# Filler matmuls on TensorE in its idle stretches across setup, the first layer, the batch-norm phase, attention and the LSTM tail

A Trainium2 kernel in raw Bass, reviewed for correctness before it was run.

## The reference

~~~python
import numpy as np
import jax
import jax.numpy as jnp
def _softmax(x, axis=-1):
    return jax.nn.softmax(x, axis=axis)
def _gelu(x):
    return jax.nn.gelu(x, approximate=True)
def _silu(x):
    return jax.nn.silu(x)
def _sigmoid(x):
    return jax.nn.sigmoid(x)
def _layernorm(x, axis=-1, eps=1e-05):
    m = jnp.mean(x, axis=axis, keepdims=True)
    v = jnp.var(x, axis=axis, keepdims=True)
    return (x - m) / jnp.sqrt(v + eps)
def _scatter_add(tgt, idx, src, axis=0):
    return tgt.at[idx].add(src)
def _segment_sum(src, seg, n):
    return jax.ops.segment_sum(src, seg, n)
kernel_name = 'mk_adj_resnorm_d4_adj_r2_0f46ea'
def setup_inputs(seed: int=0):
    np.random.seed(seed)
    _w = jnp.asarray
    def _rec_inputs():
        import jax
        import jax.numpy as jnp
        _gk = jax.random.key(seed)
        x = -0.0003929 + 0.9999 * jax.random.normal(jax.random.fold_in(_gk, 1), (32, 256, 128), jnp.float32)
        _a = jax.random.bernoulli(jax.random.fold_in(_gk, 2), 0.015625, (256, 256))
        _a = jnp.logical_or(_a, jnp.swapaxes(_a, -1, -2))
        _a = jnp.logical_or(_a, jnp.eye(256, dtype=bool))
        _af = _a.astype(jnp.float32)
        _af = _af / jnp.maximum(_af.sum(-1, keepdims=True), 1.0)
        adj = _af
        return (x, adj)
    x, adj = _rec_inputs()
    def _L0_gnn_setup():
        import jax, jax.numpy as jnp
        import numpy as np
        B, N, D = (128, 256, 128)
        def _make_adj(k):
            a = jax.random.uniform(k, (N, N), dtype=jnp.float32)
            mask = (jax.random.uniform(jax.random.fold_in(k, 1), (N, N)) < 4.0 / N).astype(jnp.float32)
            a = a * mask
            return a / (a.sum(axis=1, keepdims=True) + 1e-08)
        key = jax.random.key(seed)
        ks = jax.random.split(key, 8)
        x = jax.random.normal(ks[0], (B, N, D), dtype=jnp.float32)
        adj_in = _make_adj(ks[1])
        adj_out = _make_adj(ks[2])
        bias_in = jax.random.normal(ks[3], (N, D), dtype=jnp.float32) * 0.02
        bias_out = jax.random.normal(ks[4], (N, D), dtype=jnp.float32) * 0.02
        gate_w_in = jax.random.normal(ks[5], (D, 1), dtype=jnp.float32) * 0.02
        gate_b_in = jnp.zeros((N, 1), dtype=jnp.float32)
        gate_w_out = jax.random.normal(ks[6], (D, 1), dtype=jnp.float32) * 0.02
        gate_b_out = jnp.zeros((N, 1), dtype=jnp.float32)
        loop_gate = jax.random.normal(ks[7], (D, 1), dtype=jnp.float32) * 0.02
        return {'x': x, 'adj_in': adj_in, 'adj_out': adj_out, 'bias_in': bias_in, 'bias_out': bias_out, 'gate_w_in': gate_w_in, 'gate_b_in': gate_b_in, 'gate_w_out': gate_w_out, 'gate_b_out': gate_b_out, 'loop_gate': loop_gate}
    _L0_gnn_all = _L0_gnn_setup()
    _L0_gnn_in = {k: v for k, v in _L0_gnn_all.items() if k in ('bias_in', 'bias_out', 'gate_w_in', 'gate_b_in', 'gate_w_out', 'gate_b_out', 'loop_gate')}
    del _L0_gnn_all
    def _L1_gnn_setup():
        import jax, jax.numpy as jnp
        import numpy as np
        EPS = 1e-05
        def _batchnorm(x, gamma, beta):
            mu = jnp.mean(x, axis=0)
            var = jnp.var(x, axis=0)
            return (x - mu) * jax.lax.rsqrt(var + EPS) * gamma + beta
        key = jax.random.key(seed)
        ks = jax.random.split(key, 4)
        b, n, d, h, o = (32, 1024, 128, 256, 128)
        features = jax.random.normal(ks[0], (b, n, d), dtype=jnp.float32)
        A = jax.random.uniform(ks[1], (n, n), dtype=jnp.float32)
        lim1 = float(np.sqrt(6.0 / (d + h)))
        W1 = jax.random.uniform(ks[2], (h, d), minval=-lim1, maxval=lim1, dtype=jnp.float32)
        b1 = jnp.zeros((h,), jnp.float32)
        lim2 = float(np.sqrt(6.0 / (h + o)))
        W2 = jax.random.uniform(ks[3], (o, h), minval=-lim2, maxval=lim2, dtype=jnp.float32)
        b2 = jnp.zeros((o,), jnp.float32)
        g1 = jnp.ones((h,), jnp.float32)
        be1 = jnp.zeros((h,), jnp.float32)
        g2 = jnp.ones((o,), jnp.float32)
        be2 = jnp.zeros((o,), jnp.float32)
        return {'features': features, 'A': A, 'W1': W1, 'b1': b1, 'g1': g1, 'be1': be1, 'W2': W2, 'b2': b2, 'g2': g2, 'be2': be2}
    _L1_gnn_all = _L1_gnn_setup()
    _L1_gnn_in = {k: v for k, v in _L1_gnn_all.items() if k in ('W1', 'b1', 'g1', 'be1', 'W2', 'b2', 'g2', 'be2')}
    del _L1_gnn_all
    def _L2_gnn_setup():
        import jax, jax.numpy as jnp
        import numpy as np
        ALPHA = 0.2
        key = jax.random.key(seed)
        k1, k2, k3, k4 = jax.random.split(key, 4)
        B, N, Fin, Fout = (8, 1024, 128, 128)
        h = jax.random.normal(k1, (B, N, Fin), dtype=jnp.float32)
        adj = jax.random.randint(k2, (N, N), 0, 2).astype(jnp.float32)
        adj = jnp.maximum(adj, jnp.eye(N, dtype=jnp.float32))
        def xavier(k, shape, gain=1.414):
            fan_in, fan_out = (shape[0], shape[1])
            a = gain * np.sqrt(6.0 / (fan_in + fan_out))
            return jax.random.uniform(k, shape, dtype=jnp.float32, minval=-a, maxval=a)
        W = xavier(k3, (Fin, Fout))
        a = xavier(k4, (2 * Fout, 1))
        return {'h': h, 'adj_matrix': adj, 'W': W, 'a': a}
    _L2_gnn_all = _L2_gnn_setup()
    _L2_gnn_in = {k: v for k, v in _L2_gnn_all.items() if k in ('W', 'a')}
    del _L2_gnn_all
    def _L3_gnn_setup():
        import jax, jax.numpy as jnp
        import numpy as np
        B, T, D, H = (64, 1024, 128, 128)
        MAX_SKIP = 4
        def _lstm_last(Wih, Whh, bih, bhh, xs):
            N, _, Hd = xs.shape
            bias = bih + bhh
            def step(carry, x_t):
                h, c = carry
                g = x_t @ Wih.T + h @ Whh.T + bias
                i, f, gg, o = jnp.split(g, 4, axis=-1)
                c = jax.nn.sigmoid(f) * c + jax.nn.sigmoid(i) * jnp.tanh(gg)
                h = jax.nn.sigmoid(o) * jnp.tanh(c)
                return ((h, c), None)
            init = (jnp.zeros((N, Hd), xs.dtype), jnp.zeros((N, Hd), xs.dtype))
            (h_last, _), _ = jax.lax.scan(step, init, jnp.swapaxes(xs, 0, 1))
            return h_last
        key = jax.random.key(seed)
        ks = jax.random.split(key, 8)
        s = 0.05
        x = jax.random.normal(ks[0], (B, T, D), jnp.float32)
        adj = jax.random.uniform(ks[1], (T, T), jnp.float32) / T
        Wg0 = jax.random.normal(ks[2], (D, H), jnp.float32) * s
        bg0 = jnp.zeros((H,), jnp.float32)
        Wg1 = jax.random.normal(ks[3], (H, H), jnp.float32) * s
        bg1 = jnp.zeros((H,), jnp.float32)
        Wih = jax.random.normal(ks[4], (MAX_SKIP, 4 * H, H), jnp.float32) * s
        Whh = jax.random.normal(ks[5], (MAX_SKIP, 4 * H, H), jnp.float32) * s
        bih = jax.random.normal(ks[6], (MAX_SKIP, 4 * H), jnp.float32) * s
        bhh = jax.random.normal(ks[7], (MAX_SKIP, 4 * H), jnp.float32) * s
        return dict(x=x, adj=adj, Wg0=Wg0, bg0=bg0, Wg1=Wg1, bg1=bg1, Wih=Wih, Whh=Whh, bih=bih, bhh=bhh)
    _L3_gnn_all = _L3_gnn_setup()
    _L3_gnn_in = {k: v for k, v in _L3_gnn_all.items() if k in ('Wg0', 'bg0', 'Wg1', 'bg1', 'Wih', 'Whh', 'bih', 'bhh')}
    del _L3_gnn_all
    return {'x': x, 'adj': adj, 'L0_gnn_bias_in': _L0_gnn_in['bias_in'], 'L0_gnn_bias_out': _L0_gnn_in['bias_out'], 'L0_gnn_gate_w_in': _L0_gnn_in['gate_w_in'], 'L0_gnn_gate_b_in': _L0_gnn_in['gate_b_in'], 'L0_gnn_gate_w_out': _L0_gnn_in['gate_w_out'], 'L0_gnn_gate_b_out': _L0_gnn_in['gate_b_out'], 'L0_gnn_loop_gate': _L0_gnn_in['loop_gate'], 'L1_gnn_W1': _L1_gnn_in['W1'], 'L1_gnn_b1': _L1_gnn_in['b1'], 'L1_gnn_g1': _L1_gnn_in['g1'], 'L1_gnn_be1': _L1_gnn_in['be1'], 'L1_gnn_W2': _L1_gnn_in['W2'], 'L1_gnn_b2': _L1_gnn_in['b2'], 'L1_gnn_g2': _L1_gnn_in['g2'], 'L1_gnn_be2': _L1_gnn_in['be2'], 'L2_gnn_W': _L2_gnn_in['W'], 'L2_gnn_a': _L2_gnn_in['a'], 'L3_gnn_Wg0': _L3_gnn_in['Wg0'], 'L3_gnn_bg0': _L3_gnn_in['bg0'], 'L3_gnn_Wg1': _L3_gnn_in['Wg1'], 'L3_gnn_bg1': _L3_gnn_in['bg1'], 'L3_gnn_Wih': _L3_gnn_in['Wih'], 'L3_gnn_Whh': _L3_gnn_in['Whh'], 'L3_gnn_bih': _L3_gnn_in['bih'], 'L3_gnn_bhh': _L3_gnn_in['bhh']}
def reference(x, adj, L0_gnn_bias_in, L0_gnn_bias_out, L0_gnn_gate_w_in, L0_gnn_gate_b_in, L0_gnn_gate_w_out, L0_gnn_gate_b_out, L0_gnn_loop_gate, L1_gnn_W1, L1_gnn_b1, L1_gnn_g1, L1_gnn_be1, L1_gnn_W2, L1_gnn_b2, L1_gnn_g2, L1_gnn_be2, L2_gnn_W, L2_gnn_a, L3_gnn_Wg0, L3_gnn_bg0, L3_gnn_Wg1, L3_gnn_bg1, L3_gnn_Wih, L3_gnn_Whh, L3_gnn_bih, L3_gnn_bhh):
    import jax
    import jax.numpy as jnp
    def _L0_gnn_ref(x, adj_in, adj_out, bias_in, bias_out, gate_w_in, gate_b_in, gate_w_out, gate_b_out, loop_gate):
        import jax, jax.numpy as jnp
        import numpy as np
        B, N, D = (128, 256, 128)
        def _make_adj(k):
            a = jax.random.uniform(k, (N, N), dtype=jnp.float32)
            mask = (jax.random.uniform(jax.random.fold_in(k, 1), (N, N)) < 4.0 / N).astype(jnp.float32)
            a = a * mask
            return a / (a.sum(axis=1, keepdims=True) + 1e-08)
        msg_in = (jnp.einsum('nm,bmd->bnd', adj_in, x) + bias_in) * jax.nn.sigmoid(x @ gate_w_in + gate_b_in)
        msg_out = (jnp.einsum('nm,bmd->bnd', adj_out, x) + bias_out) * jax.nn.sigmoid(x @ gate_w_out + gate_b_out)
        msg_loop = x * jax.nn.sigmoid(x @ loop_gate)
        return jax.nn.relu(msg_in + msg_out + msg_loop)
    def _L1_gnn_ref(features, A, W1, b1, g1, be1, W2, b2, g2, be2):
        import jax, jax.numpy as jnp
        import numpy as np
        EPS = 1e-05
        def _batchnorm(x, gamma, beta):
            mu = jnp.mean(x, axis=0)
            var = jnp.var(x, axis=0)
            return (x - mu) * jax.lax.rsqrt(var + EPS) * gamma + beta
        b, n, d = features.shape
        A_norm = A + jnp.eye(n, dtype=A.dtype)
        deg = jnp.sum(A_norm, axis=0) + jnp.sum(A_norm, axis=1) - jnp.diagonal(A_norm)
        dinv = jax.lax.rsqrt(deg)
        A_hat = A_norm * dinv[:, None] * dinv[None, :]
        agg = jnp.einsum('nm,bmd->bnd', A_hat, features)
        x = agg.reshape(-1, d)
        h = jax.nn.relu(_batchnorm(x @ W1.T + b1, g1, be1))
        out = h @ W2.T + b2
        out = _batchnorm(out, g2, be2)
        return out.reshape(b, n, -1)
    def _L2_gnn_ref(h, adj_matrix, W, a):
        import jax, jax.numpy as jnp
        import numpy as np
        ALPHA = 0.2
        Fout = W.shape[1]
        Wh = jnp.einsum('bnf,fo->bno', h, W)
        a1, a2 = (a[:Fout, 0], a[Fout:, 0])
        s1 = Wh @ a1
        s2 = Wh @ a2
        e = s1[:, :, None] + s2[:, None, :]
        e = jnp.where(e >= 0, e, ALPHA * e)
        e = jnp.where(adj_matrix[None] == 0, -jnp.inf, e)
        attention = jax.nn.softmax(e, axis=-1)
        h_prime = jnp.einsum('bij,bjo->bio', attention, Wh)
        return h_prime
    def _L3_gnn_ref(x, adj, Wg0, bg0, Wg1, bg1, Wih, Whh, bih, bhh):
        import jax, jax.numpy as jnp
        import numpy as np
        B, T, D, H = (64, 1024, 128, 128)
        MAX_SKIP = 4
        def _lstm_last(Wih, Whh, bih, bhh, xs):
            N, _, Hd = xs.shape
            bias = bih + bhh
            def step(carry, x_t):
                h, c = carry
                g = x_t @ Wih.T + h @ Whh.T + bias
                i, f, gg, o = jnp.split(g, 4, axis=-1)
                c = jax.nn.sigmoid(f) * c + jax.nn.sigmoid(i) * jnp.tanh(gg)
                h = jax.nn.sigmoid(o) * jnp.tanh(c)
                return ((h, c), None)
            init = (jnp.zeros((N, Hd), xs.dtype), jnp.zeros((N, Hd), xs.dtype))
            (h_last, _), _ = jax.lax.scan(step, init, jnp.swapaxes(xs, 0, 1))
            return h_last
        h = jax.nn.relu(jnp.einsum('ts,bsh->bth', adj, x @ Wg0 + bg0))
        h = jax.nn.relu(jnp.einsum('ts,bsh->bth', adj, h @ Wg1 + bg1))
        Bv, Tv, Hd = h.shape
        for p in range(1, MAX_SKIP + 1):
            nw = Tv // p
            wins = h[:, :nw * p, :].reshape(Bv * nw, p, Hd)
            last = _lstm_last(Wih[p - 1], Whh[p - 1], bih[p - 1], bhh[p - 1], wins)
            idx = jnp.arange(nw) * p + (p - 1)
            h = h.at[:, idx, :].set(last.reshape(Bv, nw, Hd))
        return h
    x = _layernorm(x + _L0_gnn_ref(x, adj, adj, L0_gnn_bias_in, L0_gnn_bias_out, L0_gnn_gate_w_in, L0_gnn_gate_b_in, L0_gnn_gate_w_out, L0_gnn_gate_b_out, L0_gnn_loop_gate), axis=-1)
    x = _layernorm(x + _L1_gnn_ref(x, adj, L1_gnn_W1, L1_gnn_b1, L1_gnn_g1, L1_gnn_be1, L1_gnn_W2, L1_gnn_b2, L1_gnn_g2, L1_gnn_be2), axis=-1)
    x = _layernorm(x + _L2_gnn_ref(x, adj, L2_gnn_W, L2_gnn_a), axis=-1)
    x = _layernorm(x + _L3_gnn_ref(x, adj, L3_gnn_Wg0, L3_gnn_bg0, L3_gnn_Wg1, L3_gnn_bg1, L3_gnn_Wih, L3_gnn_Whh, L3_gnn_bih, L3_gnn_bhh), axis=-1)
    return x
_drawn_inputs = setup_inputs
def setup_inputs(seed=0):
    import zlib
    import numpy as np
    out = dict(_drawn_inputs(seed))
    spreads = {'L0_gnn_gate_b_in': (0.0, 0.8),
     'L0_gnn_gate_b_out': (0.0, 0.8),
     'L1_gnn_b1': (0.0, 0.8),
     'L1_gnn_g1': (1.0, 0.2),
     'L1_gnn_be1': (0.0, 0.1),
     'L1_gnn_b2': (0.0, 0.8),
     'L1_gnn_g2': (1.0, 0.2),
     'L1_gnn_be2': (0.0, 0.1),
     'L3_gnn_bg0': (0.0, 0.8),
     'L3_gnn_bg1': (0.0, 0.8)}
    factors = {'L0_gnn_bias_in': 8.0,
     'L0_gnn_bias_out': 8.0,
     'L0_gnn_gate_w_in': 4.631,
     'L0_gnn_gate_w_out': 5.154,
     'L0_gnn_loop_gate': 3.483,
     'L3_gnn_Wg0': 8.0,
     'L3_gnn_Wg1': 8.0,
     'L3_gnn_Wih': 7.008,
     'L3_gnn_Whh': 8.0,
     'L3_gnn_bih': 2.851,
     'L3_gnn_bhh': 2.907}
    for name, (base, spread) in spreads.items():
        noise = np.random.default_rng([zlib.crc32(name.encode()), seed]).standard_normal(out[name].shape)
        drawn = base * np.exp(spread * noise) if base else spread * noise
        out[name] = jnp.asarray(drawn.astype(out[name].dtype))
    for name, factor in factors.items():
        out[name] = (out[name] * factor).astype(out[name].dtype)
    return out
~~~

## The kernel before

This version passed the check below.

Parts that the change does not touch are left out, as marked.

~~~python
from collections import namedtuple
from contextlib import ExitStack
import concourse.bass as bass
import numpy as np
from concourse import mybir
from concourse.alu_op_type import AluOpType as ALU
F32 = mybir.dt.float32
ACT = mybir.ActivationFunctionType
AX = mybir.AxisListType
P = 128
BATCH, NODES, FEAT = 32, 256, 128
NC = NODES // P
GB = 4
GROUPS = BATCH // GB
TILES = NC * GB
COLS = GB * NODES
HID = 256
HC = HID // P
BANK = 512
SKIPS = 4
NX = 4
EPS = 1e-5
SLOPE = 0.2
MASKED = -1e30
STEPS = [(1, 0, 0, NODES // 2), (1, 0, NODES // 2, NODES // 2)]
for _p in range(2, SKIPS + 1):
    STEPS += [(_p, _s, 0, NODES // _p) for _s in range(_p)]
NSTEP = len(STEPS)
I, F, G, O = range(4)
def gates_of(k):
    return [I, G, O] if STEPS[k][1] == 0 else [I, G, F, O]
GATE_AT = {}
# ... lines 33 to 35 left out
NGATE = len(GATE_AT)
FORGETS = [sum(STEPS[j][1] > 0 for j in range(k)) for k in range(NSTEP + 1)]
LAST_BEFORE = {p: max(k for k in range(NSTEP) if STEPS[k][0] < p) for p in range(2, SKIPS + 1)}
EARLY = {}
# ... lines 40 to 43 left out
NEARLY = _at
LATER = {}
# ... lines 46 to 50 left out
NLATER = _at
Front = namedtuple("Front", "PA PB AB X2 X2T MS E1 E2 WH Z Z2 kk1 kk2 MX ZM MM EB S4 RD")
def build(nc, x, xt, adj, early_in, later_in, lstm_w, out):
    ctx = ExitStack()
    with ctx:
        def sb(name, shape):
            return ctx.enter_context(nc.sbuf_tensor(name, [P] + shape, F32))
        def sem(name):
            return ctx.enter_context(nc.semaphore(name))
        def reach(eng, s, n):
            if isinstance(n, int) and n <= 0:
                return
            eng.wait_ge(s, n)
        X1 = sb("X1", [GROUPS, TILES * P])
        HB = sb("HB", [HC, GROUPS * COLS])
# ... lines 66 to 68 left out
        HS = late[:, 3, 0:2 * BANK].rearrange("p (k n) -> p k n", k=2)
        ZF = late[:, 3, 2 * BANK:4 * BANK]
        AN = late[:, 0, 0:BANK].rearrange("p (c n) -> p c n", c=NC)
        DGS = late[:, 2, 0:P]
        four = sb("four", [NX, TILES * P])
        XIN = four
        Z2 = four[:, 0]
        OUT = four[:, 2:4]
        one_a = sb("one_a", [COLS])
        one_b = sb("one_b", [COLS])
        AG = S0T = one_b
        one_c = sb("one_c", [COLS])
        U = one_c
        one_d = sb("one_d", [COLS])
        H0T = one_d
        V = [one_d, one_a]
        Z = sb("Z", [TILES * P])
        X2 = sb("X2", [TILES * P])
        Y = sb("Y", [TILES * P])
        V2 = Y
        WH = sb("WH", [TILES, P + 2])
        HT = sb("HT", [2, COLS])
        raw = sb("raw", [8, BANK])
        raw_f = raw[:]
        XT = raw[:].rearrange("p (k r) n -> p k (r n)", k=NX)
        TG = [raw_f[:, q, :] for q in range(4)]
        TC, CA, CF, CELL = (raw_f[:, 4 + q, :] for q in range(4))
        WT = sb("WT", [2, SKIPS * 4, P])
        ident = sb("ident", [P])
        AD = sb("AD", [2, NC, NODES])
        ADJ, ADJT = AD[:, 0], AD[:, 1]
        AHT = sb("AHT", [NC, NODES])
        SUMS = sb("SUMS", [NODES])
        ones = sb("ones", [P])
        NEG = sb("NEG", [NC, NODES])
        early = sb("early", [NEARLY])
# ... lines 105 to 111 left out
        GW = first("GW")
        GBI = first("GBI")
        BIO = first("BIO").rearrange("p (k c d) -> p k c d", k=2, c=NC)
        AR, WTR, W1T, WX = rest("AR"), rest("WTR"), rest("W1T"), rest("WX")
        W2T = rest("W2T").rearrange("p (c d) -> p c d", c=HC)
        WG = rest("WG").rearrange("p (k d) -> p k d", k=2)
        BG1 = rest("BG1")
        WA2 = sb("WA2", [P])
        BL = sb("BL", [SKIPS, 4])
# ... lines 121 to 123 left out
        GZ = sb("GZ", [TILES, 4])
        GT = sb("GT", [TILES, 4])
        GG = [sb(f"GG{k}", [TILES, 4]) for k in range(2)]
        GS = [sb(f"GS{k}", [TILES]) for k in range(2)]
        ST1 = sb("ST1", [HC, GROUPS * 2, 6])
        ST2 = sb("ST2", [GROUPS * 2, 6])
        BN = sb("BN", [8, HC])
        BNM = sb("BNM", [HC, 2])
        STL = [sb(f"STL{k}", [TILES, 6]) for k in range(3)]
        SUM = [sb(f"SUM{k}", [TILES, 2]) for k in range(3)]
        DIF = [sb(f"DIF{k}", [TILES]) for k in range(3)]
        SQD = [sb(f"SQD{k}", [TILES]) for k in range(3)]
        MEAN = [sb(f"MEAN{k}", [TILES]) for k in range(3)]
        VAR = [sb(f"VAR{k}", [TILES]) for k in range(3)]
        RSD = [sb(f"RSD{k}", [TILES]) for k in range(3)]
        OFF = [sb(f"OFF{k}", [TILES]) for k in range(3)]
        MX, ZM, MM, EB, S4, RD = ([sb(f"{n}{k}", [TILES]) for k in range(2)] for n in ("MX", "ZM", "MM", "EB", "S4", "RD"))
        PA = ctx.enter_context(nc.psum_tensor("PA", [P, 2 * BANK], F32))
        PB = ctx.enter_context(nc.psum_tensor("PB", [P, 2 * BANK], F32))
        QQ = ctx.enter_context(nc.psum_tensor("QQ", [P, 4 * BANK], F32))
        Q = [QQ[:, k * BANK:(k + 1) * BANK] for k in range(4)]
        def banks(a, b):
            return [b[:, 0:BANK], b[:, BANK:], a[:, 0:BANK], a[:, BANK:]]
        def tiles(buf, n):
            return buf.rearrange("p (t n) -> p t n", n=n)
        QA, QB = QQ[:, 0:2 * BANK], QQ[:, 2 * BANK:]
        spare = raw[:].rearrange("p k n -> p (k n)")
        flat = four[:].rearrange("p k n -> p (k n)")
        fronts = [
            Front(PA, PB, banks(PA, PB), X2, one_a, MS, E1, E2, WH, Z, Z2, 0, 1, MX[0], ZM[0], MM[0], EB[0], S4[0], RD[0]),
            Front(QA, QB, banks(QA, QB), spare[:, 0:COLS], one_c, tiles(spare[:, COLS:3 * COLS], NODES),
                  tiles(late[:, 3, :], NODES), tiles(HT[:].rearrange("p k n -> p (k n)"), NODES),
# ... lines 156 to 161 left out
        (adj_in, early_ok, later_ok, lstm_in, sent0, sent1,
         ident0, ident_ok, exponent_ok, zero_ok, masks_ok) = (sem(n) for n in (
             "adj_in", "early_ok", "later_ok", "lstm_in", "sent0", "sent1", "ident0", "ident_ok", "exponent_ok", "zero_ok", "masks_ok"))
        x_in = [sem(f"x_in{k}") for k in range(NX)]
        xt_in = [sem(f"xt_in{k}") for k in range(NX)]
# ... lines 167 to 178 left out
        (yt_ok, y_ps, z1_ok, x2t_ps, x2t_ok, s2_ps, wh_ps, wh_ok, max_ok, s4_ok, eb_a, eb_b, eb_ok, lin_ok, exps_ok,
         e_ok, et_ps, pt_ok, att_ps, rd_ok, z2_ok, sp_ps, sp_ok, y0_ps, y0_ok, h0_ok, y1_ps,
         y1_ok, h1_ps, h1_ok, ht_ps, zf_ok) = (sem(n) for n in (
             "yt_ok", "y_ps", "z1_ok", "x2t_ps", "x2t_ok", "s2_ps", "wh_ps", "wh_ok", "max_ok", "s4_ok", "eb_a",
             "eb_b", "eb_ok", "lin_ok", "exps_ok", "e_ok", "et_ps", "pt_ok", "att_ps", "rd_ok", "z2_ok", "sp_ps",
             "sp_ok", "y0_ps", "y0_ok", "h0_ok", "y1_ps", "y1_ok", "h1_ps", "h1_ok", "ht_ps",
             "zf_ok"))
        g_ps, g_ok, ca_ok, cf_ok, cell_ok, tc_ok, h_ok = (
# ... lines 187 to 196 left out
        ORDER = [(c, b) for c in range(NC) for b in range(GB)]
# ... lines 198 to 207 left out
        def by_batch(buf):
            return buf.rearrange("p (n b) -> p b n", b=GB)
        def pairs(run, first, count):
            assert count % 2 == 0
            return first, count // 2, run
        def upto(n):
            return min(n, GROUPS)
# ... lines 215 to 249 left out
        def _(pool):
# ... lines 251 to 258 left out
            def rstd(k, kk, g):
                pool.wait_ge(ln[k]["var"], g + 1)
                pool.tensor_tensor(RSD[kk][:], VAR[kk][:], pw[:], ALU.pow).then_inc(ln[k]["rstd"], 1)
                if k in (0, 2) or (k == 1 and g < 2):
                    pool.wait_ge(ln[k]["mean"], g + 1)
                    pool.wait_ge(ln[k]["rstd"], g + 1)
# ... lines 265 to 267 left out
                def wide(k):
                    return BIO[:, k].unsqueeze(2).broadcast_to([P, NC, GB, P])
                def gate(k):
                    return GG[g % 2][:, :, k:k + 1].rearrange("p (c b) q -> p c b q", c=NC).broadcast_to([P, NC, GB, P])
                pool.wait_ge(gate_g, g + 1)
                reach(pool, mix1, TILES * (g - 1))
                v = V[g % 2][:].rearrange("p (c b d) -> p c b d", c=NC, b=GB)
                v2 = V2[:].rearrange("p (c b d) -> p c b d", c=NC, b=GB)
                pool.tensor_tensor(v, wide(0), gate(0), ALU.mult).then_inc(bias_a, 1)
                pool.tensor_tensor(v2, wide(1), gate(1), ALU.mult).then_inc(bias_b, 1)
                pool.wait_ge(bias_a, g + 1)
                pool.wait_ge(bias_b, g + 1)
                pool.tensor_tensor(V[g % 2][:], V[g % 2][:], V2[:], ALU.add).then_inc(bias_ok, 1)
            def with_loop(g):
                pool.wait_ge(bias_ok, g + 1)
                pool.wait_ge(loop_ok, TILES * (g + 1))
                pool.tensor_tensor(V[g % 2][:], V[g % 2][:], U[:], ALU.add).then_inc(both_ok, 1)
            pool.wait_ge(early_ok, 16)
            biases(0)
            with_loop(0)
            for g in range(GROUPS):
                if g + 1 < GROUPS:
                    biases(g + 1)
                rstd(0, 0, g)
                if g + 1 < GROUPS:
                    with_loop(g + 1)
            for k in range(2):
                pool.wait_ge(bn_var, k + 1)
                n = HC if k == 0 else 1
                pool.tensor_tensor(BN[:, 1 + 3 * k, 0:n], BN[:, 3 * k, 0:n], pw[:, 0:n], ALU.pow).then_inc(bn_rstd, 1)
            pool.wait_ge(yt_ok, 1)
            def scaled(g):
                if g >= GROUPS:
                    return
                o2 = O2T[:, g * COLS:(g + 1) * COLS]
                pool.tensor_scalar(o2, o2, BN[:, 4, 0:1], BN[:, 5, 0:1], ALU.mult, ALU.add).then_inc(yt_ok, 1)
            def tail(g, par):
                rstd(3, 2, g)
                pool.wait_ge(ln[3]["rstd"], g + 1)
                reach(pool, sent[par], (g - par) * 8)
                for t in range(TILES):
                    pool.tensor_scalar(OUT[:, par, t * P:(t + 1) * P], ZF[:, t * P:(t + 1) * P], MEAN[2][:, t:t + 1],
                                       RSD[2][:, t:t + 1], ALU.add, ALU.mult).then_inc(ln[3]["out"], 1)
            def weights(g):
                f = front(g)
                for b in range(GB):
                    pool.wait_ge(lin_ok, GB * g + b + 1)
                    reach(pool, et_ps, GB * before(g))
                    pool.tensor_tensor(f.E1[:, b:TILES:GB], f.E2[:, b:TILES:GB], f.MS[:, 2 * b:2 * b + 2], ALU.add).then_inc(e_ok, 1)
            def slot(s, par, A, B, L, T):
                if A:
                    rstd(1, 0, s)
                if T:
                    tail(s - 3, 1 - par)
                if A:
                    weights(s)
                    scaled(s + 2)
                    rstd(2, 1, s)
            scaled(1)
            rstd(1, 0, 0)
            rstd(1, 2, 1)
            scaled(2)
            scaled(3)
            weights(0)
            weights(1)
            rstd(2, 1, 0)
            rstd(2, 2, 1)
            slots(slot)
        @block.tensor
        def _(pe):
            def setup():
                pe.wait_ge(ident_ok, 1)
                pe.wait_ge(zero_ok, 2)
                for m in range(NC):
                    pe.matmul(Q[1][:, 0:NODES], ones[:], ADJT[:, m, :], start=(m == 0), stop=(m == NC - 1))
                pe.wait_ge(later_ok, 16)
                pe.matmul(Q[2][:, 0:P + 1], WTR, AR, start=True, stop=True).then_inc(setup_pe, 1)
                pe.wait_ge(setup_dve, 1)
                for c in range(NC):
                    for m in range(NC):
                        mm = pe.transpose(PA[:, m * NODES + c * P:m * NODES + (c + 1) * P], AN[:, c, m * P:(m + 1) * P], ident[:])
                mm.then_inc(setup_pe, 1)
            pe.wait_ge(adj_in, 16)
            def gates(g):
                pe.wait_ge(xt_in[g % NX], 16 * (g // NX + 1))
                if g == 0:
                    pe.wait_ge(early_ok, 16)
                reach(pe, gate_z, g)
                for c, b in ORDER:
                    at = (c * GB + b) * 4
                    mm = pe.matmul(Q[3][:, at:at + 4], turned(XT[:, g % NX], c, b), GW, start=True, stop=True)
                mm.then_inc(gate_ps, 1)
            def neighbours(g):
                pe.wait_ge(x_in[g % NX], 16 * (g // NX + 1))
                reach(pe, mix1, TILES * g)
                for n in range(NC):
                    for m in range(NC):
                        mm = pe.matmul(PB[:, n * BANK:(n + 1) * BANK], ADJT[:, m, n * P:(n + 1) * P],
                                       XIN[:, g % NX, m * BANK:(m + 1) * BANK], start=(m == 0), stop=(m == NC - 1))
                mm.then_inc(agg0_ps, 1)
            def spread(g):
                pe.wait_ge(ln[0]["out"], TILES * (g + 1))
                if g == 0:
                    pe.wait_ge(setup_dve, 2)
                reach(pe, agg1_ok, g)
                for b in range(GB):
                    for m in range(NC):
                        mm = pe.matmul(PA[:, b * NODES:(b + 1) * NODES], tile_of(X1, g, m, b), AHT[:, m, :],
                                       start=(m == 0), stop=(m == NC - 1))
                mm.then_inc(agg1_ps, 1)
            def widen(g):
                pe.wait_ge(agg1_ok, g + 1)
                for r in range(4):
                    q, h = divmod(r, HC)
                    n = 4 * g + r
                    reach(pe, hid_ok, n - 2)
                    pe.matmul(Q[n % 3][:], W1T[:, h * P:(h + 1) * P], AG[:, q * BANK:(q + 1) * BANK],
                              start=True, stop=True).then_inc(hid_ps, 1)
            gates(0)
            pe.wait_ge(adj_in, 16)
            neighbours(0)
            gates(1)
            setup()
            gates(2)
            for g in range(1, GROUPS + 1):
                if g < GROUPS:
                    neighbours(g)
                spread(g - 1)
                if g + 2 < GROUPS:
                    gates(g + 2)
                widen(g - 1)
            pe.wait_ge(hid_ok, 4 * GROUPS)
            def output1(g):
                pe.wait_ge(act_ok, 2 * (g + 1))
                for q in range(2):
                    reach(pe, out2_ok, 2 * (g - 2) + q + 1)
                    for h in range(HC):
                        mm = pe.matmul(Q[2 * (g % 2) + q][:], W2T[:, h, :], HB[:, h, g * COLS + q * BANK:g * COLS + (q + 1) * BANK],
                                       start=(h == 0), stop=(h == HC - 1))
                    mm.then_inc(out2_ps, 1)
            for g in range(GROUPS):
                output1(g)
            def a_residual(g):
                pe.wait_ge(yt_ok, g + 1)
                reach(pe, z2_ok, TILES * before(g))
                for c, b in ORDER:
                    at = g * COLS + b * NODES + c * P
                    mm = pe.transpose(tile(front(g).PA, c, b), O2T[:, at:at + P], ident[:])
                mm.then_inc(y_ps, 1)
            def a_turn(g):
                pe.wait_ge(ln[1]["out"], TILES * (g + 1))
                reach(pe, sp_ok, before(g))
                for c, b in ORDER:
                    mm = pe.transpose(turned(front(g).PA, c, b), tile(front(g).X2, c, b), ident[:])
                mm.then_inc(x2t_ps, 1)
            def a_scores(g):
                pe.wait_ge(x2t_ok, g + 1)
                reach(pe, y0_ok, before(g))
                f = front(g)
                for q in range(2):
                    mm = pe.matmul(f.PB[:, q * BANK:(q + 1) * BANK], WA2[:], f.X2T[:, q * BANK:(q + 1) * BANK],
                                   start=True, stop=True)
                mm.then_inc(s2_ps, 1)
            def a_project(g, c):
                if c:
                    pe.wait_ge(wh_ok, NC * g + c)
                for b in range(GB):
                    mm = pe.matmul(front(g).PA[:, b * NODES:b * NODES + P + 1], turned(front(g).X2T, c, b), WX, start=True, stop=True)
                mm.then_inc(wh_ps, 1)
            def a_turn_e(g):
                f = front(g)
                for b in range(GB):
                    pe.wait_ge(exps_ok, GB * g + b + 1)
                    if b == 0:
                        pe.wait_ge(max_ok, TILES * (g + 1))
                        reach(pe, y1_ok, before(g))
                    if b == 2:
                        pe.wait_ge(wh_ok, NC * (g + 1))
                        reach(pe, h1_ok, before(g))
                    for c in range(NC):
                        for m in range(NC):
                            at = m * NODES + c * P
                            mm = pe.transpose(f.AB[b][:, at:at + P], f.E1[:, c * GB + b, m * P:(m + 1) * P], ident[:])
                    mm.then_inc(et_ps, 1)
            def a_attend(g, batches):
                f = front(g)
                for b in batches:
                    pe.wait_ge(pt_ok, GB * g + b + 1)
                    for c in range(NC):
                        for m in range(NC):
                            mm = pe.matmul(f.AB[b][:, c * NODES:c * NODES + P + 2],
                                           f.MS[:, 2 * b + m, c * P:(c + 1) * P], f.WH[:, m * GB + b, :],
                                           start=(m == 0), stop=(m == NC - 1))
                    mm.then_inc(att_ps, 1)
            def a_spread0(g):
                pe.wait_ge(ln[2]["out"], TILES * (g + 1))
                pe.wait_ge(z1_ok, upto(g + 2))
                for b in range(GB):
                    for m in range(NC):
                        mm = pe.matmul(PA[:, b * NODES:(b + 1) * NODES], tile_of(X1, g, m, b), ADJT[:, m, :],
                                       start=(m == 0), stop=(m == NC - 1))
                mm.then_inc(sp_ps, 1)
            def a_weigh0(g):
                pe.wait_ge(sp_ok, g + 1)
                reach(pe, zf_ok, g - 1)
                for q in range(2):
                    mm = pe.matmul(PB[:, q * BANK:(q + 1) * BANK], WG[:, 0, :], S0T[:, q * BANK:(q + 1) * BANK],
                                   start=True, stop=True)
                mm.then_inc(y0_ps, 1)
            def a_weigh1(g):
                pe.wait_ge(h0_ok, g + 1)
                pe.wait_ge(max_ok, upto(g + 2) * TILES)
                for c, b in ORDER:
                    mm = pe.matmul(tile(PB, c, b), turned(H0T, c, b), WG[:, 1, :], start=True, stop=True)
                mm.then_inc(y1_ps, 1)
            def a_spread1(g):
                pe.wait_ge(y1_ok, g + 1)
                pe.wait_ge(wh_ok, upto(g + 2) * NC)
                for b in range(GB):
                    for m in range(NC):
                        mm = pe.matmul(PA[:, b * NODES:(b + 1) * NODES], tile(Y, m, b), ADJT[:, m, :],
                                       start=(m == 0), stop=(m == NC - 1))
                mm.then_inc(h1_ps, 1)
            def lstm_x(g, par, k):
                p, s, _, nw = STEPS[k]
                if k == 0:
                    pe.wait_ge(h1_ok, g + 1)
                    pe.wait_ge(z2_ok, TILES * 2) if g == 0 else None
                elif s == 0 and p > 1:
                    pe.wait_ge(h_ok, NSTEP * g + LAST_BEFORE[p] + 1)
                for q in gates_of(k):
                    before = max((j for (kk, qq), j in GATE_AT.items() if qq == q and kk < k), default=None)
                    last = max(j for (kk, qq), j in GATE_AT.items() if qq == q)
                    reach(pe, g_ok, NGATE * g + before + 1 if before is not None else NGATE * (g - 1) + last + 1)
                    mm = pe.matmul(steps_view(Q[q], k), WT[:, 0, (p - 1) * 4 + q, :], ht_view(par, k),
                                   start=True, stop=(s == 0))
                    if s == 0:
                        mm.then_inc(g_ps, 1)
            def lstm_h(g, k):
                p, s, _, nw = STEPS[k]
                if s == 0:
                    return
                pe.wait_ge(h_ok, NSTEP * g + k)
                for q in gates_of(k):
                    pe.matmul(Q[q][:, 0:nw * GB], WT[:, 1, (p - 1) * 4 + q, :], HS[:, (k - 1) % 2, 0:nw * GB],
                              start=False, stop=True).then_inc(g_ps, 1)
            def t_turn(g, par):
                pe.wait_ge(h_ok, NSTEP * (g + 1))
                pe.wait_ge(z2_ok, upto(g + 3) * TILES)
                reach(pe, y1_ok, upto(g + 2)) if g + 3 >= GROUPS else None
                for c, b in ORDER:
                    mm = pe.transpose(tile(PB, c, b), by_batch(HT[:, par])[:, b, c * P:(c + 1) * P], ident[:])
                mm.then_inc(ht_ps, 1)
            def slot(s, par, A, B, L, T):
                def x(k):
                    lstm_x(s - 2, par, k) if L else None
                def h(k):
                    lstm_h(s - 2, k) if L else None
                x(0)
                a_residual(s) if A else None
                x(1)
                t_turn(s - 3, 1 - par) if T else None
                a_spread0(s - 1) if B else None
                x(2)
                a_weigh0(s - 1) if B else None
                x(3)
                a_turn(s) if A else None
                h(3)
                if A:
                    a_scores(s)
                    a_project(s, 0)
                x(4)
                a_project(s, 1) if A else None
                x(5)
                h(5)
                x(6)
                a_weigh1(s - 1) if B else None
                h(6)
                a_spread1(s - 1) if B else None
                x(7)
                x(8)
                a_turn_e(s) if A else None
                h(8)
                x(9)
                a_attend(s, range(GB)) if A else None
                h(9)
                x(10)
                h(10)
            pe.wait_ge(bn_ok, 2)
            a_residual(0)
            a_residual(1)
            a_turn(0)
            a_scores(0)
            a_project(0, 0)
            a_turn(1)
            a_project(0, 1)
            a_scores(1)
            a_project(1, 0)
            a_project(1, 1)
            a_turn_e(0)
            a_attend(0, range(GB))
            a_turn_e(1)
            a_spread0(0)
            a_weigh0(0)
            a_attend(1, range(GB))
            a_weigh1(0)
            a_spread1(0)
            pe.wait_ge(lstm_in, 16)
            slots(slot)
        @block.scalar
        def _(act):
            def norm_apply(k, kk, z, to, g):
                act.wait_ge(ln[k]["off"], g + 1)
                for t in range(TILES):
                    act.activation(to[:, t * P:(t + 1) * P], z[:, t * P:(t + 1) * P], ACT.Identity, bias=OFF[kk][:, t:t + 1],
                                   scale=RSD[kk][:, t:t + 1]).then_inc(ln[k]["out"], 1)
            def squash(g):
                act.wait_ge(gate_z, g + 1)
                act.activation(GT[:], GZ[:], ACT.Tanh, scale=0.5).then_inc(gate_t, 1)
            def loops(g):
                act.wait_ge(gate_g, g + 1)
                reach(act, both_ok, g)
                act.wait_ge(x_in[g % NX], 16 * (g // NX + 1))
                for c, b in ORDER:
                    t = c * GB + b
                    act.activation(tile(U, c, b), tile(XIN[:, g % NX], c, b), ACT.Copy,
                                   scale=GG[g % 2][:, t, 2:3]).then_inc(loop_ok, 1)
            def hidden(g):
                act.wait_ge(agg1_ps, g + 1)
                reach(act, hid_ps, 4 * g)
                act.activation(AG[:], PA[:], ACT.Copy).then_inc(agg1_ok, 1)
                for r in range(4):
                    q, h = divmod(r, HC)
                    n = 4 * g + r
                    act.wait_ge(hid_ps, n + 1)
                    act.activation(HB[:, h, g * COLS + q * BANK:g * COLS + (q + 1) * BANK], Q[n % 3][:], ACT.Copy).then_inc(hid_ok, 1)
            squash(0)
            loops(0)
            squash(1)
            for g in range(GROUPS + 1):
                if g + 1 < GROUPS:
                    loops(g + 1)
                if g >= 1:
                    hidden(g - 1)
                norm_apply(0, 0, Z, X1[:, g], g) if g < GROUPS else None
                if g + 2 < GROUPS:
                    squash(g + 2)
            act.wait_ge(bn_ok, 1)
            with act.Fori(0, GROUPS) as g:
                for h in range(HC):
                    v = HB[:, h, bass.ds(g * COLS, COLS)]
                    act.activation(v, v, ACT.Relu, bias=BN[:, 2, h:h + 1], scale=BN[:, 1, h:h + 1]).then_inc(act_ok, 1)
            def a_turned(g):
                act.wait_ge(x2t_ps, g + 1)
                reach(act, wh_ps, NC * before(g))
                act.activation(front(g).X2T[:], front(g).PA[:], ACT.Copy).then_inc(x2t_ok, 1)
            def a_projected(g, c):
                act.wait_ge(wh_ps, NC * g + c + 1)
                reach(act, att_ps, GB * before(g))
                reach(act, eb_ok, before(g))
                act.activation(front(g).WH[:, c * GB:(c + 1) * GB, 0:P + 1],
                               front(g).PA[:].rearrange("p (b n) -> p b n", b=GB)[:, :, 0:P + 1], ACT.Copy).then_inc(wh_ok, 1)
            def a_lin(g, batches):
                act.wait_ge(s4_ok, g + 1)
                act.wait_ge(max_ok, TILES * (g + 1))
                reach(act, e_ok, GB * before(g))
                f = front(g)
                for b in batches:
                    for c in range(NC):
                        t = c * GB + b
                        e = act.activation(f.E2[:, t], f.MS[:, 2 * b + c], ACT.Relu, bias=f.S4[:, t:t + 1], scale=4.0)
                    e.then_inc(lin_ok, 1)
            def a_exps(g, batches):
                act.wait_ge(eb_ok, g + 1)
                f = front(g)
                for b in batches:
                    act.wait_ge(e_ok, GB * g + b + 1)
                    for c in range(NC):
                        t = c * GB + b
                        e = act.activation(f.E1[:, t], f.E1[:, t], ACT.Exp, bias=f.EB[:, t:t + 1], scale=SLOPE)
                    e.then_inc(exps_ok, 1)
            def a_spread(g):
                act.wait_ge(sp_ps, g + 1)
                reach(act, y0_ps, g)
                act.activation(S0T[:], PA[:], ACT.Copy).then_inc(sp_ok, 1)
            def a_relu(g):
                act.wait_ge(y0_ok, g + 1)
# ... lines 655 to 709 left out
        def _(dve):
            count = [0]
            def done(ins):
                count[0] += 1
                ins.then_inc(setup_step, 1)
                dve.wait_ge(setup_step, count[0])
            def gate_sum(g):
                dve.wait_ge(gate_ps, g + 1)
# ... lines 718 to 722 left out
            def gate_out(g):
# ... lines 724 to 728 left out
                dve.tensor_tensor(GS[g % 2][:], GG[g % 2][:, :, 0], GG[g % 2][:, :, 1], ALU.add).then_inc(gate_s, 1)
            dve.memset(WH[:], 1.0).then_inc(zero_ok, 1)
            dve.memset(ones[:], 1.0).then_inc(zero_ok, 1)
            dve.wait_ge(zero_ok, 2)
            gate_sum(0)
            dve.wait_ge(adj_in, 16)
# ... lines 735 to 758 left out
            def setup_late():
# ... lines 760 to 767 left out
                dve.wait_ge(setup_pe, 2)
                done(dve.tensor_scalar(AHT[:, 0, :], PA[:, 0:NODES], dinv[:, 0:1], None, ALU.mult))
                dve.tensor_scalar(AHT[:, 1, :], PA[:, NODES:2 * NODES], dinv[:, 1:2], None, ALU.mult).then_inc(setup_dve, 1)
            def norm_stats(k, kk, z, g):
                for t in range(TILES):
# ... lines 773 to 790 left out
            def mix(g):
# ... lines 792 to 795 left out
                for t in range(TILES):
                    dve.scalar_tensor_tensor(out=Z[:, t * P:(t + 1) * P], in0=PB[:, t * P:(t + 1) * P], scalar=GS[g % 2][:, t:t + 1],
                                             in1=V[g % 2][:, t * P:(t + 1) * P], op0=ALU.mult, op1=ALU.add).then_inc(mix1, 1)
                dve.wait_ge(mix1, TILES * (g + 1))
# ... lines 800 to 803 left out
            def hidden_stats(g):
                for r in range(4):
                    q, h = divmod(r, HC)
                    dve.wait_ge(hid_ok, 4 * g + r + 1)
                    dve.bn_stats(ST1[:, h, g * 2 + q, :], HB[:, h, g * COLS + q * BANK:g * COLS + (q + 1) * BANK]).then_inc(hid_st, 1)
            for g in range(GROUPS):
                if g + 1 < GROUPS:
# ... lines 811 to 840 left out
            for g in range(GROUPS):
                for q in range(2):
                    src = Q[2 * (g % 2) + q]
                    dve.wait_ge(out2_ps, 2 * g + 1 + q)
                    dve.bn_stats(ST2[:, g * 2 + q, :], src[:]).then_inc(out2_st, 1)
                    dve.tensor_copy(O2T[:, g * COLS + q * BANK:g * COLS + (q + 1) * BANK], src[:]).then_inc(out2_ok, 1)
            dve.wait_ge(out2_st, 2 * GROUPS)
            batch_norm(1, [ST2[:].rearrange("p a s -> p (a s)")], 1, col("b2"), col("g2"), col("be2"))
# ... lines 849 to 851 left out
            def a_sum1(g):
                dve.wait_ge(y_ps, g + 1)
                f = front(g)
                dve.tensor_tensor(f.Z[:], f.PA[:], X1[:, g, :], ALU.add).then_inc(z1_ok, 1)
                dve.wait_ge(z1_ok, g + 1)
                norm_stats(1, f.kk1, f.Z, g)
            def a_max(g):
# ... lines 859 to 861 left out
                for b in range(GB):
                    for c in range(NC):
                        t = c * GB + b
                        dve.tensor_tensor_reduce(f.MS[:, 2 * b + c], f.PB[:, b * NODES:(b + 1) * NODES], NEG[:, c], 1.0, -3e38,
                                                 ALU.add, ALU.max, f.MX[:, t:t + 1]).then_inc(max_ok, 1)
            def a_bias(g):
# ... lines 868 to 885 left out
            def a_sum2(g):
                f = front(g)
                for b in range(GB):
# ... lines 889 to 891 left out
                    for c in range(NC):
                        dve.scalar_tensor_tensor(out=tile(f.Z2, c, b), in0=f.AB[b][:, c * NODES:c * NODES + P],
                                                 scalar=f.RD[:, 2 * b + c:2 * b + c + 1], in1=tile(f.X2, c, b),
                                                 op0=ALU.mult, op1=ALU.add).then_inc(z2_ok, 1)
            def a_norm2(g):
                dve.wait_ge(z2_ok, TILES * (g + 1))
                norm_stats(2, front(g).kk2, front(g).Z2, g)
            def a_biased0(g):
                dve.wait_ge(y0_ps, g + 1)
                reach(dve, y1_ps, g)
                dve.scalar_tensor_tensor(out=H0T[:].rearrange("p (b n) -> p b n", b=GB),
                                         in0=SUMS[:].unsqueeze(1).broadcast_to([P, GB, NODES]), scalar=rest("bg0"),
                                         in1=PB[:].rearrange("p (b n) -> p b n", b=GB),
                                         op0=ALU.mult, op1=ALU.add).then_inc(y0_ok, 1)
            def a_biased1(g):
                dve.wait_ge(y1_ps, g + 1)
                reach(dve, h1_ps, g)
                dve.tensor_tensor(Y[:].rearrange("p (t d) -> p t d", d=P), PB[:].rearrange("p (t d) -> p t d", d=P),
                                  BG1.unsqueeze(1).broadcast_to([P, TILES, P]), ALU.add).then_inc(y1_ok, 1)
            def a_hidden(g, par):
                dve.wait_ge(h1_ps, g + 1)
                reach(dve, ht_ps, g - 1)
                dve.tensor_scalar(by_batch(HT[:, par]), PA[:].rearrange("p (b n) -> p b n", b=GB), 0.0, 2.0,
                                  ALU.max, ALU.mult).then_inc(h1_ok, 1)
            def lstm(g, par, k):
                p, s, _, nw = STEPS[k]
# ... lines 918 to 943 left out
            def t_sum(g):
                dve.wait_ge(ht_ps, g + 1)
                reach(dve, ln[3]["out"], TILES * g)
                dve.scalar_tensor_tensor(out=ZF[:], in0=PB[:], scalar=0.5, in1=X1[:, g, :], op0=ALU.mult,
                                         op1=ALU.add).then_inc(zf_ok, 1)
            def t_norm(g):
                dve.wait_ge(zf_ok, g + 1)
                norm_stats(3, 2, ZF, g)
            def slot(s, par, A, B, L, T):
# ... lines 953 to 978 left out
                cell(10)
            dve.memset(front(1).WH[:, :, P + 1:P + 2], 1.0).then_inc(zero_ok, 1)
            a_sum1(0)
            a_sum1(1)
# ... lines 983 to 996 left out
def kernel(x, adj, L0_gnn_bias_in, L0_gnn_bias_out, L0_gnn_gate_w_in, L0_gnn_gate_b_in, L0_gnn_gate_w_out,
# ... lines 998 to 1030 left out
    args = [nc.dram_tensor(k, v.shape, mybir.dt.from_np(v.dtype), kind="ExternalInput").ap() for k, v in arrays.items()]
    args.append(nc.dram_tensor("out_0", (GROUPS, P, TILES * P), F32, kind="ExternalOutput").ap())
# ... lines 1033 to 1037 left out
~~~

## The change

The change adds a helper, `spin`, that issues 128-column matmuls of `ones` against `ones` into PSUM space that holds no live result. The calls sit where TensorE would wait for other engines: at the start, during setup, before two of the `spread` calls, around the batch norms, in attention before `a_spread0(0)`, and in the last slots of the LSTM pipeline. Keeping the array busy should hold its clock at the full rate, so that the real matmuls after each gap run faster. No result of a filler matmul is read, and the numerical path is meant to stay unchanged.

~~~diff
--- before.py
+++ after.py
@@ -341,13 +341,19 @@
                 for m in range(NC):
                     pe.matmul(Q[1][:, 0:NODES], ones[:], ADJT[:, m, :], start=(m == 0), stop=(m == NC - 1))
                 pe.wait_ge(later_ok, 16)
                 pe.matmul(Q[2][:, 0:P + 1], WTR, AR, start=True, stop=True).then_inc(setup_pe, 1)
+                spin(Q[0][:, 0:P], 12)
                 pe.wait_ge(setup_dve, 1)
                 for c in range(NC):
                     for m in range(NC):
                         mm = pe.transpose(PA[:, m * NODES + c * P:m * NODES + (c + 1) * P], AN[:, c, m * P:(m + 1) * P], ident[:])
                 mm.then_inc(setup_pe, 1)
+            def spin(bank, count):
+                for _ in range(count):
+                    pe.matmul(bank, ones[:], ones[:], start=True, stop=True)
+            pe.wait_ge(zero_ok, 2)
+            spin(Q[0][:, 0:P], 9)
             pe.wait_ge(adj_in, 16)
             def gates(g):
                 pe.wait_ge(xt_in[g % NX], 16 * (g // NX + 1))
                 if g == 0:
@@ -365,8 +371,10 @@
                         mm = pe.matmul(PB[:, n * BANK:(n + 1) * BANK], ADJT[:, m, n * P:(n + 1) * P],
                                        XIN[:, g % NX, m * BANK:(m + 1) * BANK], start=(m == 0), stop=(m == NC - 1))
                 mm.then_inc(agg0_ps, 1)
             def spread(g):
+                if g in (0, GROUPS - 1):
+                    spin(Q[3][:, BANK - P:], 10 if g == 0 else 13)
                 pe.wait_ge(ln[0]["out"], TILES * (g + 1))
                 if g == 0:
                     pe.wait_ge(setup_dve, 2)
                 reach(pe, agg1_ok, g)
@@ -395,8 +403,9 @@
                 spread(g - 1)
                 if g + 2 < GROUPS:
                     gates(g + 2)
                 widen(g - 1)
+            spin(Q[3][:, BANK - P:], 23)
             pe.wait_ge(hid_ok, 4 * GROUPS)
             def output1(g):
                 pe.wait_ge(act_ok, 2 * (g + 1))
                 for q in range(2):
@@ -511,16 +520,21 @@
                 for q in gates_of(k):
                     pe.matmul(Q[q][:, 0:nw * GB], WT[:, 1, (p - 1) * 4 + q, :], HS[:, (k - 1) % 2, 0:nw * GB],
                               start=False, stop=True).then_inc(g_ps, 1)
             def t_turn(g, par):
+                spin(PA[:, 0:P], 7) if g == GROUPS - 1 else None
                 pe.wait_ge(h_ok, NSTEP * (g + 1))
                 pe.wait_ge(z2_ok, upto(g + 3) * TILES)
                 reach(pe, y1_ok, upto(g + 2)) if g + 3 >= GROUPS else None
                 for c, b in ORDER:
                     mm = pe.transpose(tile(PB, c, b), by_batch(HT[:, par])[:, b, c * P:(c + 1) * P], ident[:])
                 mm.then_inc(ht_ps, 1)
             def slot(s, par, A, B, L, T):
                 def x(k):
+                    if L and not A and ((not B and k in (2, 4, 7)) or (B and k == 4)):
+                        pe.wait_ge(h1_ok, GROUPS) if not B else pe.wait_ge(z2_ok, TILES * GROUPS)
+                        pe.wait_ge(sp_ok, GROUPS)
+                        spin(PA[:, 0:P], 8)
                     lstm_x(s - 2, par, k) if L else None
                 def h(k):
                     lstm_h(s - 2, k) if L else None
                 x(0)
@@ -552,11 +566,13 @@
                 a_attend(s, range(GB)) if A else None
                 h(9)
                 x(10)
                 h(10)
+            spin(PB[:, 0:P], 14)
             pe.wait_ge(bn_ok, 2)
             a_residual(0)
             a_residual(1)
+            spin(PB[:, 0:P], 24)
             a_turn(0)
             a_scores(0)
             a_project(0, 0)
             a_turn(1)
@@ -566,8 +582,10 @@
             a_project(1, 1)
             a_turn_e(0)
             a_attend(0, range(GB))
             a_turn_e(1)
+            pe.wait_ge(z2_ok, TILES)
+            spin(PB[:, 0:P], 10)
             a_spread0(0)
             a_weigh0(0)
             a_attend(1, range(GB))
             a_weigh1(0)
~~~

## The check

The check is the build for the chip, then a run in the instruction-level simulator with its race detector on. The run must end, and the outputs must be finite and agree with the reference within bounds. The ways it can end:

A. it passes
B. a data race: two accesses to the same memory (SBUF, PSUM or DRAM) that nothing orders, a PSUM bank conflict among them
C. a semaphore race: a wait that different increments can meet, or an increment or clear that is not ordered with a wait and can change what the wait sees
D. deadlock or hang: instructions wait on each other for ever, whether the build finds the cycle, the simulator stops, or the run times out
E. NaN or inf turns up in an output or on the way
F. wrong values: finite, but they differ from the reference by more than the check allows
G. a read of memory that was never written or still holds another tile's data, or an access out of bounds
H. the build refuses the kernel: no space, an operand or instruction that the hardware rules do not allow, or a check of the builder such as low-precision accumulation
I. the chip stops the program with an error

## The review, before the run

No `spin` increments a semaphore, so existing counts are unchanged. The risks are the bank each spin writes, who may still be reading it, and whether `start=True` disturbs an open accumulation.

**Q[3] in `spread` (highest risk).** `spin(Q[3][:, BANK - P:], ...)` writes columns 384–511. `gates` writes columns 0–31 of the same bank, and `gate_sum` on VectorE reads after `gate_ps`.
- The bytes are disjoint, so gate values survive. The gate groups are single start/stop matmuls, so clearing the bank's written-bits loses no partial sum.
- The bank is still shared. The Trainium skill's PSUM page says two engines in one bank and quadrant collide even at disjoint columns.
- For g = 0, PE has run `gates(2)` and then `neighbours(1)`, whose waits are `x_in[1]` and `mix1 >= 8`. Nothing waits for `gate_z >= 3`.
- If VectorE runs `gate_sum(2)` after `mix(0)`, which the order of `squash(2)` on ScalarE suggests, that read is unordered with the ten spins. The VectorE loop body is left out, so no visible line closes this. The outcome depends on whether the detector judges PSUM by bytes or by bank.
- For g = 7, `neighbours(7)` has waited for `mix1 >= 56`. `gate_sum(7)` falls before that in either likely order. The 23 spins after `widen(7)` come later still.

**Q[0] at the start and in `setup`.** Q[0] is first used by `widen(0)`, on the same engine and later. `ones` is ready through `pe.wait_ge(zero_ok, 2)`, both increments coming from VectorE memsets in order. Safe.

**PB around the batch norms (14 and 24).** The last PB reader is `mix(7)`. `spread(7)` has waited for `ln[0]["out"] >= 64`, which follows it. `a_residual(0)` and `a_residual(1)` write PA and QA. PB is next written by `a_scores(0)` on PE. Safe.

**PB before `a_spread0(0)`.** Front 0's batches 0 and 1 live in PB and are read by `a_sum2(0)`. The added `pe.wait_ge(z2_ok, TILES)` covers all eight increments of group 0. The following `a_spread0(0)` waits for `ln[2]["out"] >= 8`, which already implies it, so there is no new cycle. Safe.

**PA in the last slots.**
- Slot 8 (B and L, k = 4): `a_spread0(7)` filled PA and ScalarE copied it out. `a_weigh0(7)` and the new wait both need `sp_ok >= 8`. `z2_ok >= 64` is already required by `t_turn(5)`. `a_spread1(7)` overwrites PA later on PE. Safe.
- Slot 9 (k = 2, 4, 7): `h1_ok >= 8` was already waited for by `lstm_x` at k = 0, so `a_hidden(7)` has finished with PA. Safe.
- Slot 10, `t_turn(7)`: the same `h1_ok` holds, and nobody reads PA again. Safe.
- The LSTM groups left open between `lstm_x` and `lstm_h` are in Q[0]–Q[3], while these spins use PA. No `start=True` clears their bits.

**Same-engine overwrites.** TensorE completes matmuls in order, as the existing accumulations into one region rely on. A reader waiting on a later matmul therefore also follows the spins. Reliance on in-order completion on VectorE exists already: `out2_ok` alone covers `bn_stats` and `tensor_copy`.

**Build.** `spin` is defined before `setup()` is called, so the closure resolves. Operands are 128×128 fp32, and the output is 128 columns inside one bank. The products are finite (128), and nothing reads them.

**Deadlock.** The repeated waits in `x(k)` were already met on PE, and the `zero_ok` wait is met by the first VectorE memsets.

The least trusted place is the ten-matmul spin in `spread(0)`. The author kept clear of the gate columns, so a byte-level check passes; a bank-level check probably would not. Everything else is closed by visible waits.

Chances: A 0.52, B 0.40, C 0.02, D 0.01, E 0.01, F 0.01, G 0.01, H 0.01, I 0.01.

Forecast: A

## The result

The version failed with a data race.

~~~text
PsumBankConflict: PSUM bank conflict (core 0): DVE READ(QQ) and the earlier PE WRITE(QQ) both use PSUM bank 7, partitions 0-31, and nothing orders them: the earlier instruction is PE instruction #69 and engine DVE is only synchronized with PE instructions through #56. Two engines may not access one 2048-byte PSUM bank within the same 32-partition quadrant at the same time, reads included and whether or not their bytes overlap (here partitions 0-127 on PE and 0-127 on DVE): the bank is one single-ported RAM per partition and the hardware does not arbitrate. On trn2 the NEFF runs to completion and NRT reports TRAINIUM_NC_ERROR_TYPE_PSUM_COLLISION (NRT_EXEC_COMPLETED_WITH_ERR, code 1004), a colliding read can return corrupted data and a colliding Activation or DVE write is mostly dropped; measured for every pairing of a PE write, an Activation read or write and a DVE read or write in one block, clean across quadrants and across banks. Order the two with a semaphore wait, or put them on different banks. (neuron-cc's scheduler fences such pairs, in a pass concourse does not run; Tile serializes the accesses to each PSUM bank.)
Prior Instruction I-598 :  PE Matmult out=[dt.float32@QQ_set+1920:[[2048, 128], [1, 128]]] in=[dt.float32@ones_set:[[128, 128], [1, 128]], dt.float32@ones_set:[[128, 128], [1, 128]]] start_tensor_calc=True stop_tensor_calc=True tile_size=(128, 128) tile_position=(0, 0) 
Current Instruction I-4785 : DVE TensorTensor wait:S[gate_t]>=2 out=[dt.float32@GZ_set:[[32, 128], [1, 32]]] in=[dt.float32@QQ_set+1536:[[2048, 128], [1, 32]], dt.float32@early_set+4:[[548, 128], [1, 32]]] op=AluOpType.add  update:S[gate_z]++1
  F
~~~

## The repair

A later version passed the same check. Against the failing version:

~~~diff
--- before.py
+++ after.py
@@ -366,20 +366,23 @@
             def neighbours(g):
                 pe.wait_ge(x_in[g % NX], 16 * (g // NX + 1))
                 reach(pe, mix1, TILES * g)
                 for n in range(NC):
                     for m in range(NC):
                         mm = pe.matmul(PB[:, n * BANK:(n + 1) * BANK], ADJT[:, m, n * P:(n + 1) * P],
                                        XIN[:, g % NX, m * BANK:(m + 1) * BANK], start=(m == 0), stop=(m == NC - 1))
                 mm.then_inc(agg0_ps, 1)
             def spread(g):
-                if g in (0, GROUPS - 1):
-                    spin(Q[3][:, BANK - P:], 10 if g == 0 else 13)
+                if g == 0:
+                    spin(Q[0][:, 0:P], 10)
+                if g == GROUPS - 1:
+                    pe.wait_ge(gate_z, GROUPS)
+                    spin(Q[3][:, 0:P], 13)
                 pe.wait_ge(ln[0]["out"], TILES * (g + 1))
                 if g == 0:
                     pe.wait_ge(setup_dve, 2)
                 reach(pe, agg1_ok, g)
                 for b in range(GB):
                     for m in range(NC):
                         mm = pe.matmul(PA[:, b * NODES:(b + 1) * NODES], tile_of(X1, g, m, b), AHT[:, m, :],
                                        start=(m == 0), stop=(m == NC - 1))
                 mm.then_inc(agg1_ps, 1)
~~~

## Why

The fault is the g = 0 case of `spin(Q[3][:, BANK - P:], 10 if g == 0 else 13)` in `spread`. It puts ten TensorE writes into the bank that still holds gate sums VectorE has yet to read.

The offsets identify the operands. `Q[3]` starts at column 3 × 512 = 1536 of QQ, and `BANK - P` is 384. The PE write at `QQ_set+1920` is therefore a `Q[3]` spin. The DVE read of 32 columns at `QQ_set+1536`, which updates `gate_z`, is a `gate_sum`. PA and PB take banks 0–3, so `Q[3]` is bank 7. The two use different bytes of the same bank and the same partitions.

The PE numbers fix the trips. Counting matmuls and transposes from one:
- the first spin ends at 9, `gates(0)` at 17, `neighbours(0)` at 21 and `gates(1)` at 29;
- in `setup`, the three matmuls end at 32, the twelve spins at 44 and the four transposes at 48;
- `gates(2)` ends at 56 and `neighbours(1)` at 60;
- the ten spins of `spread(0)` are 61–70.

So #56 is the matmul that raises `gate_ps` to 3. That is exactly what `dve.wait_ge(gate_ps, g + 1)` waits for in `gate_sum(2)`. #69 is the ninth spin of `spread(0)`. The printed `gate_t>=2` fits the same trip, though the line that emits it is left out.

Nothing orders the two. `gate_sum(2)` waits for PE only up to #56. On the PE side, the first wait for `gate_sum(2)` is `reach(pe, gate_z, g)` in `gates(3)`, which comes after `spread(0)`. `neighbours(1)` waits for `mix1` ≥ 8, that is, for `mix(0)`. Since the spin ran before the read, and VectorE issues in order, `gate_sum(2)` must stand after `mix(0)`. The old version had no bank 7 write between `gates(2)` and `gates(3)`, so this conflict could not arise there.

**Repair.** `spin(Q[0][:, 0:P], 10)` for g = 0 removes the fault. The spins move to bank 4. In the lines shown, only earlier spins have touched it by then, and `widen(0)` writes it later on the same engine. PE again writes bank 7 only after `gate_z` ≥ 3. This cures the hazard; it does not merely hide it from the check.

The g = 7 lines do not bear on the printed conflict. `pe.wait_ge(gate_z, GROUPS)` states an order that the shown code already implies:
- `spread(6)` waits for `ln[0]["out"]` ≥ 56, which is `norm_apply` of group 6 on ScalarE;
- `squash(7)` comes before that `norm_apply` in ScalarE's order, and it waits for `gate_z` ≥ 8.

The explicit wait does make the move to columns `0:P` plainly safe, since those columns hold gate sums. No run shown here keeps the old g = 7 spin with only the g = 0 move.

The spins outside `spread`, including the 23 in `Q[3]`, are unchanged in the repaired version, which passed.

**Not settled.** The evidence does not show why #69 is named rather than another of the ten, nor the full VectorE order in the lines left out.

## On a chip

Yes, it can do harm if the read overlaps a spin in time. The Trainium skill's page "PSUM — Partial Sum Buffer" states that a TensorE write and a VectorE read in one bank and quadrant raise a collision error even at disjoint columns, and that the colliding read mostly gets wrong data, which here could corrupt group 2's gate values. How often the two would overlap on a chip is not shown.

## The review in hindsight

The review named the cause. It picked out the ten spins of `spread(0)` against `gate_sum(2)`, found that "Nothing waits for `gate_z >= 3`", and quoted the rule that disjoint columns still collide. It then forecast A at 0.52 against B at 0.40.

The step that went wrong is treating as open what it put as "The outcome depends on whether the detector judges PSUM by bytes or by bank". Item B of the check counts "a PSUM bank conflict" among the data races, and the hardware rule the review had just cited works by bank and quadrant. "The author kept clear of the gate columns" answers only a byte-level check, as the review itself said.

The PE order could also have been pressed further. After `gates(2)`, the first PE wait on `gate_z` is the one in `gates(3)`, which follows `spread(0)`. `squash(2)` comes after `norm_apply` of group 0 on ScalarE, which hinted at a late `gate_sum(2)`, as the review noted.

For g = 7 it relied on a "likely order" of `gate_sum(7)`. A proof from shown lines existed, through `ln[0]["out"]` in `spread(6)` and `squash(7)`. Its findings on the other spins agree with the repaired version, where they stand unchanged and pass.

## What to carry to other kernels

When filler or other extra TensorE work is added, choose its PSUM target by bank and quadrant, not by free columns. For each target bank, find the last read or write by another engine and the TensorE wait that covers it, and check that this wait stands before the new write in TensorE's own order. An existing wait protects only the writes placed after it, so an insertion between a producer and its next guarded reuse needs its own proof, whichever bank it uses: check other engines' reads and writes, live results and open accumulation groups there.
